# Ordering the reuse of the three rotating turned-x buffers in the Vector engine's attention schedule

A Trainium2 kernel in raw Bass, reviewed for correctness before it was run.

## The reference

~~~python
import numpy as np
import jax
import jax.numpy as jnp
def _softmax(x, axis=-1):
    return jax.nn.softmax(x, axis=axis)
def _gelu(x):
    return jax.nn.gelu(x, approximate=True)
def _silu(x):
    return jax.nn.silu(x)
def _sigmoid(x):
    return jax.nn.sigmoid(x)
def _layernorm(x, axis=-1, eps=1e-05):
    m = jnp.mean(x, axis=axis, keepdims=True)
    v = jnp.var(x, axis=axis, keepdims=True)
    return (x - m) / jnp.sqrt(v + eps)
def _scatter_add(tgt, idx, src, axis=0):
    return tgt.at[idx].add(src)
def _segment_sum(src, seg, n):
    return jax.ops.segment_sum(src, seg, n)
kernel_name = 'mk_xattn_seq_d1_seqx_r2_14dead'
def setup_inputs(seed: int=0):
    np.random.seed(seed)
    _w = jnp.asarray
    def _rec_inputs():
        import jax
        import jax.numpy as jnp
        _rk = jax.random.key(seed)
        x = -0.0001233 + 1 * jax.random.normal(jax.random.fold_in(_rk, 1), (32, 512, 640), jnp.float32)
        _lenS = 512 - jax.random.randint(jax.random.fold_in(_rk, 7), (32,), 0, max(1, 512 // 4) + 1, jnp.int32)
        _lenS2 = 77 - jax.random.randint(jax.random.fold_in(_rk, 8), (32,), 0, max(1, 77 // 4) + 1, jnp.int32)
        _ctx_2048P = jax.random.normal(jax.random.fold_in(_rk, 11), (32, 16, 1024), jnp.float32)
        _ctx_2048c = jax.random.dirichlet(jax.random.fold_in(_rk, 511), 0.3 * jnp.ones((16,), jnp.float32), (32, 77))
        _ctx_2048t = jnp.einsum('bsk,bkd->bsd', _ctx_2048c, _ctx_2048P)
        _ctx_2048t = _ctx_2048t * jax.lax.rsqrt(jnp.mean(jnp.square(_ctx_2048t)) + 1e-12) * 0.953939
        ctx_2048 = 0.00266749 + 0.998873 * (_ctx_2048t + 0.3 * jax.random.normal(jax.random.fold_in(_rk, 611), (32, 77, 1024), jnp.float32))
        return (x, ctx_2048)
    x, ctx_2048 = _rec_inputs()
    def _L0_xattn_setup():
        import jax, jax.numpy as jnp
        import numpy as np
        B, S, C = (2, 2048, 640)
        CA = 1024
        HEADS = 20
        HD = C // HEADS
        N_TXT, N_OBJ, N_OTH, N_IP = (77, 4, 4, 16)
        SCALE_OBJ = SCALE_OTH = SCALE_IP = 1.0
        RESCALE = 1.0
        def _heads(x):
            b, l, _ = x.shape
            return x.reshape(b, l, HEADS, HD).transpose(0, 2, 1, 3)
        def _merge(x):
            b, h, l, d = x.shape
            return x.transpose(0, 2, 1, 3).reshape(b, l, h * d)
        def _sdpa(q, k, v):
            scale = 1.0 / np.sqrt(HD).astype(np.float32)
            s = jnp.einsum('bhqd,bhkd->bhqk', q, k) * scale
            p = jax.nn.softmax(s, axis=-1)
            return jnp.einsum('bhqk,bhkd->bhqd', p, v)
        key = jax.random.key(seed)
        ks = jax.random.split(key, 16)
        g = lambda k, shp, fan: jax.random.normal(k, shp, jnp.float32) / np.sqrt(fan).astype(np.float32)
        return {'hidden_states': jax.random.normal(ks[0], (B, S, C), jnp.float32), 'encoder_hidden_states': jax.random.normal(ks[1], (B, N_TXT + N_OBJ + N_OTH + N_IP, CA), jnp.float32), 'to_q_w': g(ks[2], (C, C), C), 'to_k_w': g(ks[3], (CA, C), CA), 'to_v_w': g(ks[4], (CA, C), CA), 'to_k_object_w': g(ks[5], (CA, C), CA), 'to_v_object_w': g(ks[6], (CA, C), CA), 'to_k_others_w': g(ks[7], (CA, C), CA), 'to_v_others_w': g(ks[8], (CA, C), CA), 'to_k_ip_w': g(ks[9], (CA, C), CA), 'to_v_ip_w': g(ks[10], (CA, C), CA), 'to_out_w': g(ks[11], (C, C), C), 'to_out_b': jnp.zeros((C,), jnp.float32)}
    _L0_xattn_all = _L0_xattn_setup()
    _L0_xattn_in = {k: v for k, v in _L0_xattn_all.items() if k in ('to_q_w', 'to_k_w', 'to_v_w', 'to_k_object_w', 'to_v_object_w', 'to_k_others_w', 'to_v_others_w', 'to_k_ip_w', 'to_v_ip_w', 'to_out_w', 'to_out_b')}
    del _L0_xattn_all
    return {'x': x, 'ctx_2048': ctx_2048, 'L0_xattn_to_q_w': _L0_xattn_in['to_q_w'], 'L0_xattn_to_k_w': _L0_xattn_in['to_k_w'], 'L0_xattn_to_v_w': _L0_xattn_in['to_v_w'], 'L0_xattn_to_k_object_w': _L0_xattn_in['to_k_object_w'], 'L0_xattn_to_v_object_w': _L0_xattn_in['to_v_object_w'], 'L0_xattn_to_k_others_w': _L0_xattn_in['to_k_others_w'], 'L0_xattn_to_v_others_w': _L0_xattn_in['to_v_others_w'], 'L0_xattn_to_k_ip_w': _L0_xattn_in['to_k_ip_w'], 'L0_xattn_to_v_ip_w': _L0_xattn_in['to_v_ip_w'], 'L0_xattn_to_out_w': _L0_xattn_in['to_out_w'], 'L0_xattn_to_out_b': _L0_xattn_in['to_out_b']}
def reference(x, ctx_2048, L0_xattn_to_q_w, L0_xattn_to_k_w, L0_xattn_to_v_w, L0_xattn_to_k_object_w, L0_xattn_to_v_object_w, L0_xattn_to_k_others_w, L0_xattn_to_v_others_w, L0_xattn_to_k_ip_w, L0_xattn_to_v_ip_w, L0_xattn_to_out_w, L0_xattn_to_out_b):
    import jax
    import jax.numpy as jnp
    def _L0_xattn_ref(hidden_states, encoder_hidden_states, to_q_w, to_k_w, to_v_w, to_k_object_w, to_v_object_w, to_k_others_w, to_v_others_w, to_k_ip_w, to_v_ip_w, to_out_w, to_out_b):
        import jax, jax.numpy as jnp
        import numpy as np
        B, S, C = (2, 2048, 640)
        CA = 1024
        HEADS = 20
        HD = C // HEADS
        N_TXT, N_OBJ, N_OTH, N_IP = (77, 4, 4, 16)
        SCALE_OBJ = SCALE_OTH = SCALE_IP = 1.0
        RESCALE = 1.0
        def _heads(x):
            b, l, _ = x.shape
            return x.reshape(b, l, HEADS, HD).transpose(0, 2, 1, 3)
        def _merge(x):
            b, h, l, d = x.shape
            return x.transpose(0, 2, 1, 3).reshape(b, l, h * d)
        def _sdpa(q, k, v):
            scale = 1.0 / np.sqrt(HD).astype(np.float32)
            s = jnp.einsum('bhqd,bhkd->bhqk', q, k) * scale
            p = jax.nn.softmax(s, axis=-1)
            return jnp.einsum('bhqk,bhkd->bhqd', p, v)
        residual = hidden_states
        end = N_TXT
        ehs_txt = encoder_hidden_states[:, :end]
        ehs_obj = encoder_hidden_states[:, end:end + N_OBJ]
        ehs_oth = encoder_hidden_states[:, end + N_OBJ:end + N_OBJ + N_OTH]
        ehs_ip = encoder_hidden_states[:, end + N_OBJ + N_OTH:]
        q = _heads(hidden_states @ to_q_w)
        h_txt = _sdpa(q, _heads(ehs_txt @ to_k_w), _heads(ehs_txt @ to_v_w))
        h_obj = _sdpa(q, _heads(ehs_obj @ to_k_object_w), _heads(ehs_obj @ to_v_object_w))
        h_oth = _sdpa(q, _heads(ehs_oth @ to_k_others_w), _heads(ehs_oth @ to_v_others_w))
        h_ip = _sdpa(q, _heads(ehs_ip @ to_k_ip_w), _heads(ehs_ip @ to_v_ip_w))
        out = _merge(h_txt) + SCALE_OBJ * _merge(h_obj) + SCALE_OTH * _merge(h_oth) + SCALE_IP * _merge(h_ip)
        out = out @ to_out_w + to_out_b
        out = (out + residual) / RESCALE
        return out
    x = _L0_xattn_ref(x, ctx_2048, L0_xattn_to_q_w, L0_xattn_to_k_w, L0_xattn_to_v_w, L0_xattn_to_k_object_w, L0_xattn_to_v_object_w, L0_xattn_to_k_others_w, L0_xattn_to_v_others_w, L0_xattn_to_k_ip_w, L0_xattn_to_v_ip_w, L0_xattn_to_out_w, L0_xattn_to_out_b)
    return x
_drawn_inputs = setup_inputs
def setup_inputs(seed=0):
    import zlib
    import numpy as np
    out = dict(_drawn_inputs(seed))
    spreads = {'L0_xattn_to_out_b': (0.0, 0.1)}
    factors = {}
    for name, (base, spread) in spreads.items():
        noise = np.random.default_rng([zlib.crc32(name.encode()), seed]).standard_normal(out[name].shape)
        drawn = base * np.exp(spread * noise) if base else spread * noise
        out[name] = jnp.asarray(drawn.astype(out[name].dtype))
    for name, factor in factors.items():
        out[name] = (out[name] * factor).astype(out[name].dtype)
    return out
~~~

## The kernel before

This version failed with a data race:

~~~text
RaceCondition: Single-core race (core 0)
WRITE(x_raw) without proper synchronization with prior op READ(x_raw) which is DVE instruction #278, but this WRITE is only synchronized with DVE instructions through #275.
Prior Instruction I-9080 : DVE StreamTranspose wait:S[out_added]>=4 out=[dt.float32@out_blocks_set+96:[[2560, 128], [160, 16], [1, 32]]] in=[dt.float32@x_raw_set+4096:[[5120, 128], [1, 512]]]  update:S[out_turned]++1
Current Instruction I-9083 : DVE StreamTranspose out=[dt.float32@x_raw_set+4096:[[5120, 128], [1, 512]]] in=[dt.float32@x_raw_set+96:[[5120, 128], [160, 16], [1, 32]]]  update:S[xt_turned]++1
~~~

Parts that the change does not touch are left out, as marked.

~~~python
import concourse.bass as bass
from concourse import mybir
from contextlib import ExitStack
F32, F32R = mybir.dt.float32, mybir.dt.float32r
ALU = mybir.AluOpType
ACT = mybir.ActivationFunctionType
AX = mybir.AxisListType
B, S, C = 32, 512, 640
N_TXT, CA = 77, 1024
HD = 32
P = 128
CC = C // P
KC = CA // P
QT = S // P
HG = P // HD
GK = HG * N_TXT
SQ = 32
KB = -(-N_TXT // SQ)
REST = N_TXT - (KB - 1) * SQ
ROW = (HG - 1) * N_TXT + KB * SQ + 1
K_ROW = 80
CQ = C // (P // SQ)
CK = CA // (P // SQ)
SCALE = HD ** -0.5
TOK = B * N_TXT
HALF = C // 2
DMA = 16
TB = 256
BLOCKS = -(-TOK // TB)
LAST = TOK - (BLOCKS - 1) * TB
WSLOTS = 8
BANKS = 8
OUTS = 3
CTILES = TB // P
def orders(*steps):
    return [[(word[0], int(word[1:] or 0)) for word in step.split()] for step in steps]
TENSOR = orders("S V Q2 O-8 Q3 O-7 F1 F2",
# ... lines 38 to 41 left out
SCALAR = orders("K U V S0 S1 S2 S3 S4 S5 S6 F1 S7 F2",
# ... lines 43 to 46 left out
VECTOR = orders("P-9 M H W Z-9 R0 R1 T0 R2 T1 Q2 R3 T2 R4 T3 P-8 R5 T4 Z-8 R6 T5 Y5 Q3 R7 T6 Y6 T7 Y7",
# ... lines 48 to 51 left out
POOL = orders("W N0 N1 N2 N3 N4 N5 N6 N7 F1 F2",
# ... lines 53 to 56 left out
SYNC = orders("A C1 B", "A G-2 B", "A B", "A C2 B", "A G-1 B")
TENSOR_END = orders("O152 V156 V157 O153 E158 O154 E159 O155 O156 O157 O158 O159")[0]
VECTOR_LAST = orders("P-1 Z-1 M H W R0 R1 T0 P0 R2 T1 R3 T2 R4 T3 P1 R5 T4 R6 T5 P2 R7 T6 T7")[0]
VECTOR_END = orders("W157 Z150 Z151 Z152 P153 Z153 W158 P154 W159 Z154 P155 P156 Z155 P157 Z156 P158 Z157 P159 Z158 Z159")[0]
ROUNDS = B // 2
PHASES = CC * ROUNDS
XT = 3
def tokens_of(j):
    return LAST if j == BLOCKS - 1 else TB
def cross_attention(nc, x, ctx, wq, wk, wv, wo, bias, out):
    k_scratch = nc.dram_tensor("k_scratch", (C, TOK), F32, kind="Internal").ap()
    v_scratch = nc.dram_tensor("v_scratch", (TOK, C), F32, kind="Internal").ap()
    p_scratch = nc.dram_tensor("p_scratch", (4, KB, P, HG * P), F32, kind="Internal").ap()
    with ExitStack() as stack:
        def sbuf(name, shape, dtype=F32):
            return stack.enter_context(nc.sbuf_tensor(name, shape, dtype))
# ... lines 73 to 78 left out
        x_loaded = stack.enter_context(nc.semaphore("x_loaded"))
# ... lines 80 to 83 left out
def project_context(nc, stack, ctx, wq, wk, wv, wo, kept, k_scratch, v_scratch, x_v, x_loaded):
    def sem(name):
        return stack.enter_context(nc.semaphore(name))
    with ExitStack() as memory:
        def sbuf(name, shape, dtype=F32):
            return memory.enter_context(nc.sbuf_tensor(name, shape, dtype))
        I = P // SQ
# ... lines 91 to 98 left out
        bank = [memory.enter_context(nc.psum_tensor(f"p1_bank{i}", [P, 512], F32)) for i in range(BANKS)]
    LOADS = ([(wk, k, 2) for k in range(0, KC, 2)] + [(wv, k, 2) for k in range(0, KC, 2)]
             + [(wq, 0, 2), (wq, 2, 2), (wq, 4, 1)] + [(wo, 0, 2), (wo, 2, 2), (wo, 4, 1)])
    CHUNKS = [(load, dram, k0 + k) for load, (dram, k0, count) in enumerate(LOADS) for k in range(count)]
    WK, WV, WQ, WO = (range(a, b) for a, b in
                      ((0, KC), (KC, 2 * KC), (2 * KC, 2 * KC + CC), (2 * KC + CC, 2 * KC + 2 * CC)))
    SPLIT_INTO = [wk_s] * KC + [wv_s] * KC + [wq_s] * CC + [wo_s] * CC
# ... lines 106 to 119 left out
    TU = KC // 2
    VU = CTILES * 2
# ... lines 122 to 132 left out
    LATE = first_unit("V", BLOCKS - 1)
# ... lines 134 to 209 left out
    def scalar(act):
# ... lines 211 to 267 left out
        return lambda u, late_bank: value_out(BLOCKS - 1, u, late_bank)
    def vector(dve):
        def split_weights(which):
            for n in which:
                dve.wait_ge(w_high, n + 1)
                nc.vector.tensor_tensor(split_part(n, 1), staged(n), split_part(n, 0).bitcast(F32),
                                        ALU.subtract).then_inc(w_split, 1)
        def turn_context(j, u):
            n = tokens_of(j) // SQ
            if j == 0 and u % (TU // 2) == 0:
                dve.wait_ge(first_loaded[u // (TU // 2)], DMA * I)
            if j > 0 and u == 0:
                dve.wait_ge(c_loaded[j % 2], DMA * I * ((j + 1) // 2))
            if TU * j + u >= 2:
                dve.wait_ge(t_split, TU * j + u - 1)
            blocks_in = ctx_raw[:, j % 2, 0:n, 2 * u * SQ:2 * (u + 1) * SQ]
            nc.vector.transpose(ctx_turned[:, u % 2, :, 0:n * SQ].rearrange("p k (n q) -> p k n q", q=SQ),
                                blocks_in.rearrange("p n (k q) -> p k n q", q=SQ)).then_inc(t_turned, 1)
        def context_low(j, u):
            tokens = tokens_of(j)
            dve.wait_ge(t_high, TU * j + u + 1)
            nc.vector.tensor_tensor(context_of(j)[:, 1, 2 * u:2 * u + 2, 0:tokens],
                                    ctx_turned[:, u % 2, :, 0:tokens],
# ... lines 291 to 314 left out
    def tensor(pe):
        PASSES = ((0, 0), (1, 0), (0, 1))
# ... lines 317 to 367 left out
def attend(nc, project, x_v, bias, out_v, kept, k_scratch, v_scratch, p_scratch, x_loaded):
    with ExitStack() as stack:
        def sbuf(name, shape, dtype=F32):
            return stack.enter_context(nc.sbuf_tensor(name, shape, dtype))
        def sem(name):
            return stack.enter_context(nc.semaphore(name))
# ... lines 374 to 395 left out
        ring_bank = [stack.enter_context(nc.psum_tensor(f"p2_ring{i}", [P, 512], F32)) for i in range(2)]
        s_bank = stack.enter_context(nc.psum_tensor("p2_scores", [P, HG + 2, 512], F32))
# ... lines 398 to 408 left out
        xt_turned, xt_high, xt_low_even, xt_low_odd = (sem("xt_turned"), sem("xt_high"), sem("xt_low_even"),
                                                       sem("xt_low_odd"))
        out_done, out_added, out_turned, out_stored = (sem("out_done"), sem("out_added"), sem("out_turned"),
                                                       sem("out_stored"))
        GROUPS = CC * B
        FIRST_HALF, SECOND_HALF = (2, 3), (0, 1)
        END = (GROUPS - 2, GROUPS - 1)
        LATE = project["late"]
# ... lines 417 to 475 left out
        def _(sp):
# ... lines 477 to 485 left out
            def store_out(b, i):
                sp.wait_ge(out_turned, CC * (b + 1))
                sp.dma_start(out_v[b][i], out_blocks[i * SQ:(i + 1) * SQ, :, :]).then_inc(out_stored, DMA)
            def load_end_values(e):
# ... lines 490 to 500 left out
                             turned[n % 2][:, :, :, :, :].rearrange("p k h t q -> p k (h t q)"))\
                  .then_inc(probs_written[n % 2], DMA)
            def read_probs(n):
                sp.wait_ge(probs_written[n % 2], DMA * (n // 2 + 1))
                for k in range(KB):
                    rows = min(SQ, N_TXT - k * SQ)
                    sp.dma_start(probs_t[n % 2][k * SQ:k * SQ + rows, :, :, :].rearrange("p i h c -> p i (h c)"),
                                 p_scratch[n % 4, k].rearrange("(i p) c -> p i c", p=SQ)[0:rows])\
                      .then_inc(probs_read[n % 2], DMA)
            for i in range(P // SQ):
                sp.dma_start(bias_t[i * SQ:(i + 1) * SQ, :], bias.rearrange("(i k s) -> i s k", i=P // SQ, s=SQ)[i],
                             allow_slow_non_contiguous=True)\
                  .then_inc(bias_loaded, DMA)
            sp.wait_ge(project["unit_done"], LATE)
            project["wait_stored"](sp, LATE - CC)
            load_k(0)
            for n in range(CC):
                load_v(n)
            for k in range(PHASES):
                for kind, index in steps(SYNC, k):
                    if kind == "A":
                        if k >= 2:
                            sp.wait_ge(pv_done, 2 * k - 2)
                            for n in (2 * k + 1, 2 * k + 2):
                                if n < END[0]:
                                    load_v(n)
                        if k >= 1:
                            read_probs(2 * k - 2)
                            read_probs(2 * k - 1)
                        if k == 3:
                            project["wait_stored"](sp, project["units"])
                        if k == PHASES - 1:
                            sp.wait_ge(q_done, GROUPS)
                            load_end_values(0)
                            load_end_values(1)
                    elif kind == "B":
                        for n in (2 * k, 2 * k + 1):
                            if n < END[0]:
                                write_probs(n)
                    elif kind == "C":
                        if index >= 2:
                            sp.wait_ge(s_done, CC * (index - 1))
                        load_k(index)
                    elif kind == "G":
                        for i in range(P // SQ):
                            store_out(index, i)
            for i in range(P // SQ):
                store_out(B - 2, i)
            for i in (0, 1):
                store_out(B - 1, i)
            sp.wait_ge(out_stored, DMA * (P // SQ) * B)
        @block.gpsimd
        def _(pool):
            late_store = project["gpsimd"](pool)
            late_store(0)
            nc.gpsimd.memset(probs[:, :, GK:ROW], 0.0).then_inc(probs_zero, 1)
            def normalise(n, t):
                pool.wait_ge(rsum_ready, QT * n + t + 1)
                nc.gpsimd.tensor_tensor(heads_of(t), heads_of(t),
                                        rsum[:, n % 2, t, :].unsqueeze(2).to_broadcast([P, HG, N_TXT]),
                                        ALU.mult).then_inc(probs_ready, 1)
            def ot_low_part(n):
                b, g = divmod(n, CC)
                pool.wait_ge(ot_high, n + 1)
                nc.gpsimd.tensor_tensor(o_t[b % 2][:, 1, g, :], pv_raw, o_t[b % 2][:, 0, g, :].bitcast(F32),
                                        ALU.subtract).then_inc(ot_low_first, 1)
            def xt_low_part(b, c):
                pool.wait_ge(xt_high, CC * b + c + 1)
                nc.gpsimd.tensor_tensor(x_t[:, 1, c, :], x_turned[b % XT][:, c, :], x_t[:, 0, c, :].bitcast(F32),
                                        ALU.subtract).then_inc(xt_low_odd, 1)
            for c in (1, 3):
                xt_low_part(0, c)
            for k in range(PHASES):
                for kind, index in steps(POOL, k):
                    if kind == "N":
                        normalise(2 * k + index // QT, index % QT)
                    elif kind == "W":
                        ot_low_part(2 * k - 4)
                    elif kind == "L":
                        xt_low_part(*divmod(index, CC))
                    elif kind == "F":
                        late_store(index)
            ot_low_part(GROUPS - 4)
        @block.scalar
        def _(act):
            late_evacuation = project["scalar"](act)
            def load_x(b):
                for i in range(P // SQ):
                    act.wait_ge(xt_turned, CC * b)
                    act.dma_start(x_blocks[i * SQ:(i + 1) * SQ, :, :], x_v[b][i]).then_inc(x_loaded, DMA)
            def exps(n, t):
                if t == 0:
                    act.wait_ge(max_ready, 3 * (n // 2) + (3 if n % 2 else 2))
                if n > 0:
                    act.wait_ge(probs_turned, QT * (n - 1) + t + 1)
                for h in range(HG):
                    at, column = score_place(n % 2, t, h)
                    last = nc.scalar.activation(heads_of(t)[:, h, :], s_bank[:, at, column:column + N_TXT],
                                                ACT.Exp, bias=negmax_of(n % 2, t, h),
                                                accum_out=sums[:, n % 2, t, h:h + 1])
                last.then_inc(exp_done, 1)
            def copy_values(n):
                act.wait_ge(pv_done, n + 1)
                if n == 0:
                    project["wait_stored"](act, project["units"])
                else:
                    act.wait_ge(ot_low_first, n // 2)
                nc.scalar.activation(pv_raw, bank_of("V", n)[:, :], ACT.Copy).then_inc(pv_copied, 1)
            def ot_high_part(n, source):
                b, g = divmod(n, CC)
                if n % 2:
                    act.wait_ge(pv_done, n + 1)
                else:
                    act.wait_ge(pv_copied, n // 2 + 1)
                nc.scalar.activation(o_t[b % 2][:, 0, g, :], source, ACT.Copy).then_inc(ot_high, 1)
            def end_high_part(e):
                act.wait_ge(pv_done, END[e] + 1)
                nc.scalar.activation(end_columns(e, 0), s_bank[:, 0:HG, 0:P], ACT.Copy).then_inc(ot_high, 1)
            def xt_high_part(b, c):
                act.wait_ge(xt_turned, CC * b + c + 1)
                if b > 0:
                    act.wait_ge(q_done, CC * b)
                nc.scalar.activation(x_t[:, 0, c, :], x_turned[b % XT][:, c, :], ACT.Copy).then_inc(xt_high, 1)
            for c in range(CC):
                xt_high_part(0, c)
            late_evacuation(0, bank_of("F", 0))
            load_x(1)
            for k in range(PHASES):
                for kind, index in steps(SCALAR, k):
                    if kind == "S":
                        exps(2 * k + index // QT, index % QT)
                    elif kind == "K":
                        copy_values(2 * k - 4)
                    elif kind == "U":
                        ot_high_part(2 * k - 4, pv_raw)
                    elif kind == "V":
                        ot_high_part(2 * k - 3, bank_of("V", 2 * k - 3)[:, :])
                    elif kind == "F":
                        late_evacuation(index, bank_of("F", index))
                    elif kind == "X":
                        xt_high_part(*divmod(index, CC))
                    elif kind == "D":
                        load_x(index)
            copy_values(GROUPS - 4)
            ot_high_part(GROUPS - 4, pv_raw)
            ot_high_part(GROUPS - 3, bank_of("V", GROUPS - 3)[:, :])
            end_high_part(0)
            end_high_part(1)
            for i in (2, 3):
                act.wait_ge(out_turned, CC * B)
                act.dma_start(out_v[B - 1][i], out_blocks[i * SQ:(i + 1) * SQ, :, :]).then_inc(out_stored, DMA)
        @block.vector
        def _(dve):
            project["vector"](dve)
            def first_maxima(k):
                dve.wait_ge(s_done, 2 * k + 2)
                nc.vector.tensor_reduce(neg_first[:, :, :],
                                        s_bank[:, 0:HG, 0:QT * N_TXT].rearrange("p h (t k) -> p h t k", k=N_TXT),
                                        AX.X, ALU.max, negate=True).then_inc(max_ready, 1)
                nc.vector.tensor_reduce(neg_second[:, 2:HG, :].rearrange("p a (b t) -> p (a b) t", t=2),
                                        s_bank[:, 0:HG, QT * N_TXT:(QT + 2) * N_TXT]
                                        .rearrange("p h (t k) -> p h t k", k=N_TXT),
                                        AX.X, ALU.max, negate=True).then_inc(max_ready, 1)
            def second_maxima():
                nc.vector.tensor_reduce(neg_second[:, 0:2, :],
                                        s_bank[:, HG:HG + 2, 0:QT * N_TXT].rearrange("p h (t k) -> p h t k", k=N_TXT),
                                        AX.X, ALU.max, negate=True).then_inc(max_ready, 1)
            def reciprocals(n, t):
                dve.wait_ge(exp_done, QT * n + t + 1)
                nc.vector.reciprocal(rsum[:, n % 2, t, :], sums[:, n % 2, t, :]).then_inc(rsum_ready, 1)
            def turn_probs(n, t):
                if n == 0 and t == 0:
                    dve.wait_ge(probs_zero, 1)
                dve.wait_ge(probs_ready, QT * n + t + 1)
                if t == 0 and n >= 2:
                    dve.wait_ge(probs_written[n % 2], DMA * (n // 2))
                nc.vector.transpose(turned[n % 2][:, :, :, t, :].rearrange("p k h q -> p h k q"),
                                    squares_of(t)).then_inc(probs_turned, 1)
            def copy_q(n):
                dve.wait_ge(q_done, n + 1)
                if n >= 2:
                    dve.wait_ge(s_done, n - 1)
                halves = [slice(2, QT), slice(0, 2)] if n % (2 * CC) == CC else [slice(0, QT)]
                for part in halves:
                    nc.vector.tensor_copy(tiles_of(q_t[n % 2][:, :])[:, part],
                                          rows_of(bank_of("Q", n)[:, :])[:, part])\
                      .then_inc(q_ready if part is halves[-1] else q_half, 1)
            def ot_low_part(n):
                b, g = divmod(n, CC)
                dve.wait_ge(ot_high, n + 1)
                nc.vector.tensor_tensor(o_t[b % 2][:, 1, g, :], bank_of("V", n)[:, :],
                                        o_t[b % 2][:, 0, g, :].bitcast(F32),
                                        ALU.subtract).then_inc(ot_low_second, 1)
            def end_low_part(e):
                dve.wait_ge(ot_high, END[e] + 1)
                nc.vector.tensor_tensor(end_columns(e, 1), s_bank[:, 0:HG, 0:P], end_columns(e, 0).bitcast(F32),
                                        ALU.subtract).then_inc(ot_low_second, 1)
            def turn_x(b, c):
                if c == 0:
                    dve.wait_ge(x_loaded, DMA * (P // SQ) * (b + 1))
                nc.vector.transpose(x_turned[b % XT][:, c, :].rearrange("p (n q) -> p n q", q=SQ),
                                    x_blocks[:, :, c * SQ:(c + 1) * SQ]).then_inc(xt_turned, 1)
            def xt_low_part(b, c):
                dve.wait_ge(xt_high, CC * b + c + 1)
                nc.vector.tensor_tensor(x_t[:, 1, c, :], x_turned[b % XT][:, c, :], x_t[:, 0, c, :].bitcast(F32),
                                        ALU.subtract).then_inc(xt_low_even, 1)
            def add_output(n):
                b, k = divmod(n, CC)
                if n == 0:
                    dve.wait_ge(bias_loaded, DMA * (P // SQ))
                dve.wait_ge(out_done, n + 1)
                tile = x_turned[b % XT][:, k, :]
                nc.vector.scalar_tensor_tensor(tile, bank_of("O", n)[:, :], bias_t[:, k:k + 1], tile,
                                               ALU.add, ALU.add).then_inc(out_added, 1)
            def turn_output(n):
                b, k = divmod(n, CC)
                dve.wait_ge(out_added, n + 1)
                if b > 0:
                    dve.wait_ge(out_stored, DMA * (P // SQ) * b)
                nc.vector.transpose(out_blocks[:, :, k * SQ:(k + 1) * SQ],
                                    x_turned[b % XT][:, k, :].rearrange("p (n q) -> p n q", q=SQ))\
                  .then_inc(out_turned, 1)
            for c in range(CC):
                turn_x(0, c)
            for c in (0, 2, 4):
                xt_low_part(0, c)
            copy_q(0)
            copy_q(1)
            for k in range(PHASES):
                for kind, index in steps(VECTOR, k):
                    if kind == "M":
                        first_maxima(k)
                    elif kind == "H":
                        second_maxima()
                    elif kind == "R":
                        reciprocals(2 * k + index // QT, index % QT)
                    elif kind == "T":
                        turn_probs(2 * k + index // QT, index % QT)
                    elif kind == "W":
                        ot_low_part(2 * k - 3)
                    elif kind == "Q":
                        copy_q(index)
                    elif kind == "L":
                        xt_low_part(*divmod(index, CC))
                    elif kind == "Y":
                        turn_x(*divmod(index, CC))
                    elif kind == "P":
                        add_output(index)
                    elif kind == "Z":
                        turn_output(index)
            for kind, n in VECTOR_END:
                if kind == "W" and n < END[0]:
                    ot_low_part(n)
                elif kind == "W":
                    end_low_part(n - END[0])
                elif kind == "P":
                    add_output(n)
                elif kind == "Z":
                    turn_output(n)
        @block.tensor
        def _(pe):
            late_unit = project["tensor"](pe)
            PASSES = ((0, 0), (1, 0), (0, 1))
            def clear_bank(kind, n):
                i = place[kind, n]
                if i < 2:
                    pe.wait_ge(project["unit_copied"], LATE - CC + i)
                    return
                was, earlier = ring[i - 2]
                if was == "F":
                    pe.wait_ge(project["unit_copied"], LATE + earlier + 1)
                elif was == "Q":
                    pe.wait_ge(q_ready, earlier + 1)
                elif was == "O":
                    pe.wait_ge(out_added, earlier + 1)
                elif earlier % 2:
                    pe.wait_ge(ot_low_second, (earlier + 1) // 2)
                else:
                    pe.wait_ge(pv_copied, earlier // 2 + 1)
            def project_q(n):
                b, g = divmod(n, CC)
                clear_bank("Q", n)
                for c in range(CC):
                    if g == 0 and c % 2 == 0:
                        pe.wait_ge(xt_low_even, 3 * b + c // 2 + 1)
                    elif g == 0:
                        pe.wait_ge(xt_low_odd, 2 * b + c // 2 + 1)
                    for i, (w, a) in enumerate(PASSES):
                        last = nc.tensor.matmul(bank_of("Q", n)[:, :], wq_s[:, w, c, g * P:(g + 1) * P],
                                                x_t[:, a, c, :], start=c == 0 and i == 0, stop=c == CC - 1 and i == 2)
                last.then_inc(q_done, 1)
            def score_tile(n, t):
                b, g = divmod(n, CC)
                for h in range(HG):
                    rows = slice(h * HD, (h + 1) * HD)
                    at, column = score_place(n % 2, t, h)
                    last = nc.tensor.matmul(s_bank[:, at, column:column + N_TXT],
                                            q_t[n % 2][rows, t * P:(t + 1) * P], k_sb[b % 2][rows, g, 0:N_TXT],
                                            start=True, stop=True)
                return last
            def scores(n):
                b, g = divmod(n, CC)
                if g == 0:
                    pe.wait_ge(k_loaded[b % 2], DMA * (b // 2 + 1))
                if n > 0 and n % 2 == 0:
                    pe.wait_ge(exp_done, QT * n)
                in_halves = n % (2 * CC) == CC
                if in_halves:
                    pe.wait_ge(q_half, n // (2 * CC) + 1)
                else:
                    pe.wait_ge(q_ready, n + 1)
                pe.sem_inc(scores_clear, 1)
                for t in FIRST_HALF:
                    score_tile(n, t)
                if n % 2:
                    pe.wait_ge(s_done, n)
                    if in_halves:
                        pe.wait_ge(q_ready, n + 1)
                    pe.sem_inc(scores_clear, 1)
                for t in SECOND_HALF:
                    last = score_tile(n, t)
                last.then_inc(s_done, 1)
            def sum_values(n):
                b, g = divmod(n, CC)
                clear_bank("V", n)
                pe.wait_ge(v_loaded[g], DMA * (b + 1))
                pe.wait_ge(probs_read[n % 2], DMA * KB * (n // 2 + 1))
                for h in range(HG):
                    last = nc.tensor.matmul(bank_of("V", n)[h * HD:(h + 1) * HD, :], v_sb[:, g, h * HD:(h + 1) * HD],
                                            probs_t[n % 2][:, :, h, :], start=True, stop=True)
                last.then_inc(pv_done, 1)
            def sum_end_values(e):
                if e == 0:
                    pe.wait_ge(v_end_loaded, DMA * 4 * (P // SQ))
                    pe.wait_ge(exp_done, QT * GROUPS)
                else:
                    pe.wait_ge(ot_low_second, END[0] // 2 + 1)
                pe.wait_ge(probs_turned, QT * (END[e] + 1))
                pe.sem_inc(scores_clear, 1)
                for k in range(KB):
                    for h in range(HG):
                        for i in range(P // SQ):
                            rows = slice(i * SQ, i * SQ + (SQ if k < KB - 1 else REST))
                            last = nc.tensor.matmul(s_bank[h * HD:(h + 1) * HD, i, 0:P],
                                                    end_values(e)[rows, k, h * HD:(h + 1) * HD],
                                                    turned[e][rows, k, h, :, :],
                                                    start=k == 0, stop=k == KB - 1)
                last.then_inc(pv_done, 1)
            def wait_values(n):
                if n in END:
                    pe.wait_ge(ot_low_second, END[0] // 2 + 1 + n - END[0])
                elif n % 2:
                    pe.wait_ge(ot_low_second, n // 2 + 1)
                else:
                    pe.wait_ge(ot_low_first, n // 2 + 1)
            def project_out(n):
                b, k = divmod(n, CC)
                clear_bank("O", n)
                for c in range(CC):
                    if k == 0 and c == 0:
                        wait_values(CC * b + CC - 2)
                        wait_values(CC * b + CC - 3)
                    if k == 0 and c == CC - 1:
                        wait_values(CC * b + CC - 1)
                    for i, (o, w) in enumerate(PASSES):
                        last = nc.tensor.matmul(bank_of("O", n)[:, :], wo_s[:, w, c, k * P:(k + 1) * P],
                                                o_t[b % 2][:, o, c, :], start=c == 0 and i == 0,
                                                stop=c == CC - 1 and i == 2)
                last.then_inc(out_done, 1)
            clear_bank("F", 0)
            late_unit(0, bank_of("F", 0))
            project_q(0)
            project_q(1)
            pe.wait_ge(project["unit_copied"], LATE)
            for phase in range(PHASES):
                for kind, index in steps(TENSOR, phase):
                    if kind == "S":
                        scores(2 * phase)
                        scores(2 * phase + 1)
                    elif kind == "V":
                        sum_values(2 * phase - 4)
                        sum_values(2 * phase - 3)
                    elif kind == "Q":
                        project_q(index)
                    elif kind == "O":
                        project_out(index)
                    elif kind == "F":
                        clear_bank("F", index)
                        late_unit(index, bank_of("F", index))
            for kind, n in TENSOR_END:
                if kind == "V":
                    sum_values(n)
                elif kind == "E":
                    sum_end_values(n - END[0])
                elif kind == "O":
                    project_out(n)
_INS = ["x", "ctx_2048", "L0_xattn_to_q_w", "L0_xattn_to_k_w", "L0_xattn_to_v_w", "L0_xattn_to_out_w",
        "L0_xattn_to_out_b"]
def kernel(**inputs):
    import numpy as np
    import concourse.bacc as bacc
# ... lines 902 to 905 left out
    x, ctx, wq, wk, wv, wo, bias = (
        nc.dram_tensor(f"in_{n}", arrays[f"in_{n}"].shape, F32, kind="ExternalInput").ap() for n in _INS)
    out = nc.dram_tensor("out", (B, S, C), F32, kind="ExternalOutput").ap()
# ... lines 909 to 912 left out
~~~

## The change

The kernel keeps three transposed copies of x (`XT = 3`). Each serves as the query projection's input, then as the residual that `add_output` updates in place, then as the source of `turn_output`. The change makes `turn_x` wait, from batch 3 on, until the output tile that last lived in the same buffer and chunk has been turned out. Instructions on one engine then carry an explicit semaphore order where program order alone was not enough.

~~~diff
--- before.py
+++ after.py
@@ -697,8 +697,10 @@
                                         ALU.subtract).then_inc(ot_low_second, 1)
             def turn_x(b, c):
                 if c == 0:
                     dve.wait_ge(x_loaded, DMA * (P // SQ) * (b + 1))
+                if b >= XT:
+                    dve.wait_ge(out_turned, CC * (b - XT) + c + 1)
                 nc.vector.transpose(x_turned[b % XT][:, c, :].rearrange("p (n q) -> p n q", q=SQ),
                                     x_blocks[:, :, c * SQ:(c + 1) * SQ]).then_inc(xt_turned, 1)
             def xt_low_part(b, c):
                 dve.wait_ge(xt_high, CC * b + c + 1)
~~~

## The check

The check is the build for the chip, then a run in the instruction-level simulator with its race detector on. The run must end, and the outputs must be finite and agree with the reference within bounds. The ways it can end:

A. it passes
B. a data race: two accesses to the same memory (SBUF, PSUM or DRAM) that nothing orders, a PSUM bank conflict among them
C. a semaphore race: a wait that different increments can meet, or an increment or clear that is not ordered with a wait and can change what the wait sees
D. deadlock or hang: instructions wait on each other for ever, whether the build finds the cycle, the simulator stops, or the run times out
E. NaN or inf turns up in an output or on the way
F. wrong values: finite, but they differ from the reference by more than the check allows
G. a read of memory that was never written or still holds another tile's data, or an access out of bounds
H. the build refuses the kernel: no space, an operand or instruction that the hardware rules do not allow, or a check of the builder such as low-precision accumulation
I. the chip stops the program with an error

## The review, before the run

**The reported race.** The reader is `turn_output(3)`, which reads chunk 3 of batch 0. The writer is `turn_x(3, 3)`, which writes chunk 3 of the same buffer because 3 % 3 = 0. The VectorE page of the Trainium skill says only that DRAIN does not make a same-engine read-after-write safe; the race message reports this write after a read as unsynchronized too, so for the check a wait or an explicit drain is needed between the two.

**Threshold of the new wait.** `out_turned` rises by one per `turn_output(n)`, in ascending n. The occupant being replaced is n = CC*(b-XT)+c, and its completion makes the count n+1. The line `dve.wait_ge(out_turned, CC * (b - XT) + c + 1)` asks for exactly that. For b=3, c=3 it asks for 4. The wait stands outside `if c == 0`, so every chunk is covered. Only DVE increments `out_turned`, so no foreign increment can meet it.

**Other accesses to `x_turned`.**
- `add_output` is covered because `turn_output` waits for `out_added`.
- ACT, Pool and DVE readers in `xt_high_part` and `xt_low_part` finish before Q, and `out_done` follows Q. Safe.
- `x_blocks` is reloaded only after `xt_turned >= CC * b`, and `turn_x` waits for all four loads. Safe.
- `out_blocks` is guarded by `out_stored >= DMA * 4 * b`. Safe.

**Deadlock through program order.** DVE now waits on its own counter, so each Z must precede its Y in the lists.
- In the visible phase 0 list, Y5 needs Z-10 from the phase before.
- Y6 needs Z-9 and Y7 needs Z-8, and both stand earlier in the same list.
- The race report proves Z-7 precedes Y8. The "through #275" fits `M H W Z-7 R0 Y8`: R0's exp chain reaches only M's second reduction.
- Y9 after Z-6, and Y10..Y14 after Z-5..Z-1, lie in omitted lines. A Y9 ahead of Z-6 would hang for ever. It would also have overwritten a live residual before this change, so the schedule was probably built around this order.

**The tail, never reached by the failed run.** That run stopped at batch 3, so the last groups deserve a fresh count. `GROUPS` is 160 and `END` is (158, 159).
- Even groups get their low part from Pool, which increments `ot_low_first`. Odd groups and both END groups get it from DVE, which increments `ot_low_second`.
- Pool's last operation is `ot_low_part(GROUPS - 4)`, n=156. It writes `o_t[1][:, 1, 1, :]` and raises `ot_low_first` to 79.
- `project_out(155)` reads that slice at c=1 in pass (1, 0).
- Before it, PE calls `wait_values(158)` and `wait_values(157)`; before c=4 it calls `wait_values(159)`. These become `ot_low_second` 80, 79 and 81.
- For an ordinary odd batch, group 5b+3 is even and waits on `ot_low_first`, which also covers 5b+1. In batch 31 that group is 158, and the `if n in END` branch moves its wait to the DVE semaphore. Group 156 loses its cover.

Transitive paths do not close this:
- `end_low_part` waits only for `ot_high`, which ACT raises without waiting on Pool's group 156.
- `copy_values(156)` waits for `ot_low_first >= 78`, which is group 154.
- `probs_turned` reaches Pool only through normalise(159, 3), which precedes the last `ot_low_part`.
- `clear_bank` for O153 to O155 waits on `pv_copied`, `ot_low_second` or `out_added`.
- `load_end_values` is partly omitted, but its visible wait is `q_done`.

No visible wait asks for `ot_low_first >= 79`. In time the Pool write very likely lands before O155, so the values would be right. A detector that follows semaphore order would still see an unordered write and read. This is the place that deserves the least trust.

**Remainder.** `ot_low_second` totals 78+1+2 = 81, matching its waits. Stores total `DMA * 4 * 32`. The change touches no shape, dtype, space or numerics.

Chances: A 26, B 55, C 1, D 13, E 1, F 2, G 1, H 1, I 0.

Forecast: B

## The result

The version failed with a data race.

~~~text
RaceCondition: Single-core race (core 0)
READ(o_t1) without proper synchronization with prior op WRITE(o_t1) which is Pool instruction #879, but this READ is only synchronized with Pool instructions through #878.
Prior Instruction I-3443 :  PL TensorTensor wait:S[ot_high]>=157 out=[dt.float32r@o_t1_set+1536:[[5120, 128], [1, 512]]] in=[dt.float32@kv_out_set:[[960, 128], [1, 512]], dt.float32@o_t1_set+1024:[[5120, 128], [1, 512]]] op=AluOpType.subtract  update:S[ot_low_first]++1
Current Instruction I-25732 :  PE Matmult out=[dt.float32@p2_ring1_set:[[512, 128], [1, 512]]] in=[dt.float32r@o_t1_set+1536:[[5120, 128], [1, 512]], dt.float32r@wo_split_set+640:[[6400, 128], [1, 128]]] start_tensor_calc=False stop_tensor_calc=False tile_size=(128, 128) tile_position=(0, 0) 
~~~

## The repair

A later version passed the same check. Against the failing version:

~~~diff
--- before.py
+++ after.py
@@ -856,18 +856,20 @@
                 else:
                     pe.wait_ge(ot_low_first, n // 2 + 1)
             def project_out(n):
                 b, k = divmod(n, CC)
                 clear_bank("O", n)
                 for c in range(CC):
                     if k == 0 and c == 0:
                         wait_values(CC * b + CC - 2)
                         wait_values(CC * b + CC - 3)
+                        if b == B - 1:
+                            wait_values(CC * b + CC - 4)
                     if k == 0 and c == CC - 1:
                         wait_values(CC * b + CC - 1)
                     for i, (o, w) in enumerate(PASSES):
                         last = nc.tensor.matmul(bank_of("O", n)[:, :], wo_s[:, w, c, k * P:(k + 1) * P],
                                                 o_t[b % 2][:, o, c, :], start=c == 0 and i == 0,
                                                 stop=c == CC - 1 and i == 2)
                 last.then_inc(out_done, 1)
             clear_bank("F", 0)
             late_unit(0, bank_of("F", 0))
~~~

## Why

**The write.** The Pool instruction in the message waits `S[ot_high]>=157`. In Pool's `ot_low_part(n)` that line is `pool.wait_ge(ot_high, n + 1)`, so n = 156. `divmod(156, CC)` gives b = 31 and g = 1, so the call writes the low part of chunk 1 in `o_t[1]`. This is the last call in Pool's program, `ot_low_part(GROUPS - 4)`. Its increment raises `ot_low_first` to 79, one for each even group from 0 to 156.

**The read.** The PE matmul reads the same bytes, `o_t1_set+1536`. It does not start an accumulation, and it reads `wo_split_set+640`. That fits c = 1, pass (1, 0) and k = 0, taking 640 as one chunk of 640 columns in the first split part. The `o_t` buffer of odd batches is read at k = 0 after group 156 only by `project_out(155)`, because O155 is the only batch-opening call in `TENSOR_END` and stands after V156 there.

**The missing order.** For k = 0, `project_out` waits for groups 5b+3 and 5b+2 before c = 0, and for 5b+4 before c = 4. Outside `END`, even groups count in `ot_low_first` and odd groups in `ot_low_second`; both `END` groups count in `ot_low_second`. In an ordinary odd batch, 5b+3 is even, so its wait on `ot_low_first` also covers the earlier even group 5b+1.

In batch 31 group 5b+3 is 158, which is in `END`. The branch `if n in END:` therefore waits for `ot_low_second` at 80. Group 157 asks for `ot_low_second` at 79, and group 159 for 81. None of the three asks for `ot_low_first` at 79, so group 156 has no wait.

No indirect path covers it either.
- `sum_end_values` waits for `probs_turned`, which leads back to Pool's normalisations. Those stand before the final `ot_low_part` in Pool's code.
- `end_low_part` waits for `ot_high`, which ACT raises without waiting for Pool's group 156.

The checker found PE ordered with Pool through #878 and not #879. This fits the last normalisation followed by the final `ot_low_part`. The omitted Pool lists leave the identity of #878 unproved.

**Relation to the change.** The wait added in `turn_x` has nothing to do with this fault. The tail lines are the same before and after. The earlier run stopped at the `x_raw` race. With the new wait the run got as far as the opening of batch 31's output projection, so that race is no longer the first failure and the new wait did not hang on the way. The tail race then became the first failure.

**The repair.** `wait_values(CC * b + CC - 4)` at b = 31 is `wait_values(156)`. That group is even and outside `END`, so PE waits for `ot_low_first` at 79. Only Pool's final call can bring the count there, so the read is truly ordered after the write. This is a cure, not a way to quiet the check.

The guard `if b == B - 1:` only limits the wait to the batch that needs it. In every other batch the existing waits already imply group 5b+1.

The wait closes no cycle. Pool's call needs `ot_high` at 157, which ACT raises after `copy_values(156)`. That call needs V156, which precedes O155 in `TENSOR_END`. The later version passed.

**Not settled.** The failing run does not show whether the numbers would have been wrong. The Pool write may have landed before the read in simulated time.

## On a chip

It could do harm: if Pool's last subtraction were late, PE would read the low part that group 146 of batch 29 left in that slice, and the last batch's output would be slightly wrong with no error. The Trainium skill's architecture page says that the engines run in parallel, synchronise only through semaphores, and that unsynchronised access to one memory is a real hazard. Nothing shown measures the timing, and O153, E158, O154 and E159 stand between V157 and O155 on PE, so whether it would happen on a chip is not run.

## The review in hindsight

The review named the fault exactly: Pool's `ot_low_part(GROUPS - 4)` against `project_out(155)` at c=1 in pass (1, 0). Two steps decided it. The first was to note that the earlier run "stopped at batch 3", so that run had not checked the later trips. The second was to test the ordinary odd-batch cover against the last batch: "In batch 31 that group is 158, and the `if n in END` branch moves its wait to the DVE semaphore. Group 156 loses its cover."

It then followed the indirect paths it could see and found that the one through `probs_turned` ends at a normalisation before Pool's last call. The message, one Pool instruction short, agrees.

One sentence went further than its evidence: "In time the Pool write very likely lands before O155, so the values would be right". No timing was worked out for it, and no run shows it. It did not affect the letter.

## What to carry to other kernels

A race report stops the run, so after a repair, review the code that the failed run never reached as if nothing had been checked there. Where one wait covers several producers because they share a counter, list the producers again for the first and last trips, and wherever a special case moves one of them to another engine or semaphore. Here an end case took the last even group out of one counter, and the even group before it silently lost its wait.
